# A change to a kernel

A Trainium2 kernel in raw Bass. Each change is traced through the code before it is run; then its result is given, and at the end why.

## The inputs

From the reference program:

~~~python
kernel_name = 'mk_xattn_ffn_d2_seqx_r8_2e4a65'
~~~

The reference program's inputs, by name, type and shape:

~~~text
x: float32 [16, 128, 128]
ctx_768: float32 [16, 128, 96]
L0_xattn_wq: float32 [128, 128]
L0_xattn_bq: float32 [128]
L0_xattn_wk: float32 [96, 128]
L0_xattn_bk: float32 [128]
L0_xattn_wv: float32 [96, 128]
L0_xattn_bv: float32 [128]
L0_xattn_wo: float32 [128, 128]
L0_xattn_bo: float32 [128]
L0_ffn_gate_w: float32 [8, 128]
L0_ffn_We: float32 [8, 128, 128]
L1_xattn_Wq: float32 [128, 1024]
L1_xattn_Wk: float32 [96, 1024]
L1_xattn_Wv: float32 [96, 1024]
L1_xattn_Wo: float32 [1024, 128]
L1_xattn_bo: float32 [128]
L1_xattn_q_down: float32 [128, 32]
L1_xattn_q_up: float32 [32, 1024]
L1_xattn_q_alpha: float32 [1]
L1_xattn_k_down: float32 [96, 32]
L1_xattn_k_up: float32 [32, 1024]
L1_xattn_k_alpha: float32 [1]
L1_xattn_v_down: float32 [96, 32]
L1_xattn_v_up: float32 [32, 1024]
L1_xattn_v_alpha: float32 [1]
L1_xattn_o_down: float32 [1024, 32]
L1_xattn_o_up: float32 [32, 128]
L1_xattn_o_alpha: float32 [1]
L1_xattn_Wk_ipa: float32 [96, 1024]
L1_xattn_Wv_ipa: float32 [96, 1024]
L1_ffn_router_w1: float32 [128, 128]
L1_ffn_router_w2: float32 [128, 16]
L1_ffn_w1: float32 [16, 128, 256]
L1_ffn_w2: float32 [16, 128, 256]
L1_ffn_w3: float32 [16, 256, 128]
~~~

## The kernel

This version passes the check below. Parts that the changes do not touch are left out, as marked.

~~~python
from contextlib import ExitStack
import concourse.bass as bass
from concourse import mybir
F32 = mybir.dt.float32
BF16 = mybir.dt.bfloat16
I32 = mybir.dt.int32
ALU = mybir.AluOpType
ACT = mybir.ActivationFunctionType
X = mybir.AxisListType.X
B, S, D = 16, 128, 128
C = 96
H = 16
# ... lines 13 to 29 left out
def after(eng, sem, value):
    if not isinstance(value, int) or value >= 1:
        eng.wait_ge(sem, value)
def there(b):
    return not isinstance(b, int) or 0 <= b < B
def there_expert(e):
    return not isinstance(e, int) or e < E1
def build_program(nc, T, out):
    with ExitStack() as ctx:
# ... lines 39 to 42 left out
        banks = ctx.enter_context(nc.psum_tensor("bank", [128, 8, BANK], F32))
        bank = [banks[:, n, :] for n in range(8)]
# ... lines 45 to 59 left out
        class Arena:
# ... lines 61 to 63 left out
            def again(self, first=0, end=None):
                self.at, self.end = first, end or self.size
            def take(self, shape, dt=F32):
# ... lines 67 to 71 left out
                assert self.at + words <= self.end, (self.at + words, self.end)
# ... lines 73 to 81 left out
        xT = sb("xT", [128, 2, 128])
# ... lines 83 to 118 left out
        lg = work.take([128, 4, E0])
# ... lines 120 to 185 left out
        ew_last = [work.take([128, words]) for e in range(4)]
        ohw_1 = work.take([128, 8, 2, 128])
        eo_1 = work.take([128, 4, 2, D])
        ctx_flat = ctx_all[:, :, :].rearrange("p b c -> p (b c)")
        ew_all = ew_first + [ctx_flat[:, words * e:words * e + words] for e in range(2)] + ew_early + ew_last
        xT4s = (xT4_early, xT4)
        xn_half, xgT = (xn_0, xn_1), (xgT_0, xgT_1)
        probs = sb("probs", [128, 2, 128])
        ex_max = sb("ex_max", [128, 2, 1])
        ex_sum = sb("ex_sum", [128, 2, 1])
        top = sb("top", [128, 2, CAP])
        top_at = sb("top_at", [128, 2, CAP], mybir.dt.uint32)
        top_at_f = sb("top_at_f", [128, 2, CAP])
        slot = sb("slot", [128, 2, 2, 2, E1])
        tok_i = sb("tok_i", [128, 1], I32)
        tok = sb("tok", [128, 1])
        e_mask = sb("e_mask", [128, E1])
        b_mask = sb("b_mask", [128, HB])
        b_pick = sb("b_pick", [128, HB], BF16)
        block = ctx.enter_context(nc.Block())
        made = named(sem, "made", "ext consts vm ident hmask masks cols bias_w bias_p bias")
        got = named(sem, "got", "x0 x1 x2 x3 ctx0 ctx1 ctx2 ctx3 qkv0 attn0 ffn0 attn1 route ew_first ew_ctx ew_early ew_last")
        x_in, ctx_in = (got.x0, got.x1, got.x2, got.x3), (got.ctx0, got.ctx1, got.ctx2, got.ctx3)
        ln = named(sem, "ln", "stats mv veps rstd")
        A = named(sem, "a", "ctx_tr cT xn xb tr xT qkv q_sb q_bf k_sb vm km qm smax maxed negT negT_sb "
                            "score exp pv rsum o proj x_new stats")
        F = named(sem, "f", "gate_tr gateT lower xn tr xT logit step ex ya yb ys0 ys1 sum x_new stats")
        W = named(sem, "w", "turned downT alpha ctx made taken added")
        Z = named(sem, "z", "xn xb tr xT q q_sb k0 k1 k0_sb k1_sb ki v v_sb vi0 vi1 score ipa_max maxed ipa_exp ipa_step ipa_p "
                            "exp sum rsum norm turned p_sb p_odd o o_sb proj x_new stats")
        R = named(sem, "r", "wide count tok picks xn tr xT hid th h logit max ex step topx top turned slot")
        G = named(sem, "g", "told oh got xg")
        X1 = named(sem, "x", "gv tanh a h eo eo_sb ohw")
        Y = named(sem, "y", "part sum x_new stored")
        def down_rows(n):
            return slice(0, RANK) if n == 0 else slice(C, C + RANK)
        FOLD_BANK = (0, 4, 5, 6, 0, 4, 0, 1, 2, 3, 0)
        KEYS_TAKEN, VALUES_TAKEN, IPA_K_TAKEN, ALL_TAKEN = 2, 4, 5, 7
        QUERIES_ADDED, ALL_ADDED = 2, 4
        HEAD_STEPS = 12
        FILL = 2
        LAST_TURNS = B - 2
        SPARE = 13
        def spare(b):
            return FILL <= b < SPARE
        def negmax_to(b):
            return TURN0[:, 128:256] if spare(b) else OUT0[:, 256:384]
        def project_to(b):
            return TURN0[:, 0:128] if spare(b) else OUT0[:, 384:512]
        def p_copied(t, n):
            done = CH * min(t, LAST_TURNS) + 2 * max(t - LAST_TURNS, 0) + n + 1
            if t < LAST_TURNS:
# ... lines 238 to 244 stand in the diff
        def dve_residual(dve, Z, t, add):
            dve.tensor_tensor(x_all[:, t, :], add, x_all[:, t, :], ALU.add).then_inc(Z.x_new, 1)
            dve.wait_ge(Z.x_new, t + 1)
        def dve_stats(dve, Z, t):
            dve.bn_stats(stats[:, t, :], x_all[:, t, :]).then_inc(Z.stats, 1)
        def own_blocks(c):
            at = CH * 128 * (c % 5)
            wide = vm_flat[:, at:at + CH * (128 + D0)].rearrange("p (g n) -> p g n", g=CH)
            return wide[:, :, 0:128].rearrange("p g (i n) -> p g i n", i=4)[:, :, :, 0:D0]
        def rw2_of(b):
            return rw2_wide[:, 128 * (b % 8):128 * (b % 8) + 128]
        def up_weights(e, n, c):
            return ew_all[e % E1][:, F1 * n + 128 * c:F1 * n + 128 * c + 128]
        def down_weights(e, c):
            return ew_all[e % E1][:, 2 * F1 + D * c:2 * F1 + D * c + D]
        def weights_of(e):
            return (got.ew_first, 4) if e < 4 else (got.ew_ctx, 2) if e < 6 else (got.ew_early, 6) if e < 12 else (got.ew_last, 4)
        def eo_of(e):
            return eo_0[:, e, :, :] if e < E1 else eo_1[:, e % 4, :, :]
        def ohw_of(e):
            return ohw_0[:, e, :, :] if e < E1 else ohw_1[:, e % 8, :, :]
        def halves(b_):
            return b_[:, :].rearrange("p (n t) -> p n t", n=2)
        FIRST_GATHERED = (7, 6, 7, 6, 0, 1, 2, 3)
        def told_in(b):
            return FIRST_GATHERED[b] if b < HB else b % 2
        def got_in(b):
            return FIRST_GATHERED[b] if b < HB else 2 + b % 2
        @block.sync
        def _(sp):
            for n in range(4):
                part = slice(4 * n, 4 * n + 4)
                sp.dma_start(x_all[:, part, :], T["x"][part, :, :].rearrange("b s d -> s b d")).then_inc(x_in[n], 16)
                sp.dma_start(ctx_all[:, part, :], T["ctx_768"][part, :, :].rearrange("b s c -> s b c")).then_inc(ctx_in[n], 16)
            for w, rows, name in ((wq1, D, "Wq"), (wk1, C, "Wk"), (wv1, C, "Wv")):
                sp.dma_start(w[0:rows, :], T["L1_xattn_" + name]).then_inc(got.attn1, 16)
            sp.dma_start(wo1[:, :, :], T["L1_xattn_Wo"].rearrange("(c p) n -> p c n", p=128)).then_inc(got.attn1, 16)
            sp.dma_start(bias1[:, :], T["L1_xattn_bo"].rearrange("(a n) -> a n", a=1).broadcast_to((128, D))).then_inc(got.attn1, 16)
            for n, name in enumerate("qkvo"):
                sp.dma_start(alpha[:, n:n + 1], T[f"L1_xattn_{name}_alpha"].rearrange("(a n) -> a n", a=1)
                             .broadcast_to((128, 1))).then_inc(got.attn1, 16)
            for n, (name, rows) in enumerate((("q", D), ("k", C), ("v", C))):
                sp.dma_start(down[0:rows, n, :], T[f"L1_xattn_{name}_down"]).then_inc(got.attn1, 16)
                sp.dma_start((up_q[:, :], wk1[C:C + RANK, :], wv1[C:C + RANK, :])[n], T[f"L1_xattn_{name}_up"])\
                    .then_inc(got.attn1, 16)
            sp.dma_start(down_o[:, :, :], T["L1_xattn_o_down"].rearrange("(c p) r -> p c r", p=128)).then_inc(got.attn1, 16)
            sp.dma_start(up_o[:, :], T["L1_xattn_o_up"]).then_inc(got.attn1, 16)
            sp.dma_start(wki[:, :], T["L1_xattn_Wk_ipa"]).then_inc(got.attn1, 16)
            sp.dma_start(wvi[:, :], T["L1_xattn_Wv_ipa"]).then_inc(got.attn1, 16)
            sp.dma_start(we[:, :, :], T["L0_ffn_We"].rearrange("e d m -> d e m")).then_inc(got.ffn0, 16)
            sp.wait_ge(A.x_new, B)
            sp.dma_start(rw1[:, :], T["L1_ffn_router_w1"]).then_inc(got.route, 16)
            sp.dma_start(rw2[:, :], T["L1_ffn_router_w2"]).then_inc(got.route, 16)
            def expert_weights(first, end):
                for e in range(first, end):
# ... lines 300 to 323 left out
        def _(pool):
# ... lines 325 to 336 left out
            pool.tensor_copy(ext[:, :, :], ident[:, 0:C].unsqueeze(1).broadcast_to((128, 2, C))).then_inc(made.ext, 1)
            pows = 0
            def rstds(first, end):
# ... lines 340 to 342 left out
                pool.tensor_tensor(rstd[:, first:end, 0], veps[:, first:end], minus_half[:, first:end], ALU.pow)\
# ... lines 344 to 356 left out
            own_rows = own_row[:, :].unsqueeze(2).broadcast_to(wide0)
            pool.wait_ge(made.masks, 1)
            pool.wait_ge(made.cols, 2 * CH)
            def round0(b):
# ... lines 361 to 368 left out
                if there(c):
                    pool.wait_ge(A.k_sb, c + 1)
                    after(pool, A.smax, 2 * (c - 2))
                    pool.tensor_tensor(km0[:, c % 3, :, :], k0T[:, c % 4, :].unsqueeze(1).broadcast_to(wide0), own_rows,
# ... lines 373 to 375 left out
                    pool.tensor_tensor(qm0[:, c % 4, :, :], q0T[:, c % 2, :].unsqueeze(1).broadcast_to(wide0), own_rows,
# ... lines 377 to 397 left out
            def norm(b, n):
                pool.wait_ge(Z.rsum, CH * b + n + 1)
                part = p1[:, b % 2, n, :, 0:ORG]
                pool.tensor_tensor(part, part, rsum1[:, b % 2, CH * n:CH * n + CH].unsqueeze(2).broadcast_to((128, CH, ORG)),
# ... lines 402 to 415 left out
            def tables():
# ... lines 417 to 425 left out
                pool.tensor_scalar(rw2_wide[:, :].rearrange("p (b n) -> p b n", b=8)[:, :, 0:E1],
                                   rw2[:, :].unsqueeze(1).broadcast_to((D, 8, E1)), 0.5, None, ALU.mult).then_inc(R.wide, 1)
# ... lines 428 to 460 left out
        def _(dve):
            means, powers = 0, 0
            def variances(stats_done, count, first, end):
                nonlocal means, powers
                dve.wait_ge(stats_done, count)
                for b in range(first, end):
                    dve.bn_aggr(mv[:, b, :], stats[:, b, :]).then_inc(ln.mv, 1)
                means += end - first
                dve.wait_ge(ln.mv, means)
                dve.tensor_scalar(veps[:, first:end], mv[:, first:end, 1], EPS, None, ALU.add).then_inc(ln.veps, 1)
                powers += 1
                return powers
            def first_statistics(first, end, loaded):
                dve.wait_ge(loaded, 16)
                for b in range(first, end):
                    dve_stats(dve, ln, b)
                return variances(ln.stats, end, first, end)
# ... lines 478 to 486 left out
            dve.tensor_copy(pick0[:, :, :], first_row[:, :].unsqueeze(2).broadcast_to((128, CH, 128))).then_inc(made.masks, 1)
# ... lines 488 to 492 left out
            def product_input():
                dve.wait_ge(got.qkv0, 16 * 6)
                dve.tensor_copy(bv0_wide[:, :], bv0[:, :].broadcast_to((128, 128))).then_inc(made.bias_w, 1)
# ... lines 496 to 503 left out
            def normalize(to, first, end, rstds_done, done):
                dve.wait_ge(ln.rstd, rstds_done)
                for b in range(first, end):
# ... lines 507 to 509 left out
                dve.wait_ge(A.smax, 2 * m + pair + 1)
                after(dve, A.negT, m - 1)
                to = negmax0[:, m % 2, :].rearrange("p (i r) -> p i r", i=4)[:, 2 * pair:2 * pair + 2, 0:CH]
                dve.tensor_reduce(to, MAX0.rearrange("p i (g n) -> p i g n", g=CH), X, ALU.max, negate=True)\
                    .then_inc(A.maxed, 1)
            def turned0(n):
                dve.wait_ge(A.negT, n + 1)
                dve.tensor_copy(negmax0T[:, n % 2, :], negmax_to(n - 1)).then_inc(A.negT_sb, 1)
            def residual0(y):
                dve.wait_ge(A.proj, y + 1)
                dve.wait_ge(A.xb, y + 1)
                dve.tensor_tensor(x_all[:, y, :], project_to(y + 2), x_all[:, y, :], ALU.add).then_inc(A.x_new, 1)
            def round0(b):
                n, m, t, y = b + 1, b + 2, b - 1, b - 2
                if -3 <= b <= -1:
                    rstd_at["first", b] = first_statistics(4 * (b + 4), 4 * (b + 5), x_in[b + 4])
                if b < FILL:
                    if there(y):
                        dve.wait_ge(A.proj, y + 1)
                    if there(n):
                        turned0(n)
                    if there(y):
                        residual0(y)
                    if there(m):
                        maxima0(m, 0)
                else:
                    if there(m):
                        maxima0(m, 0)
                    if there(n):
                        dve.wait_ge(A.negT, n + 1)
                    if there(y):
                        residual0(y)
                    if there(n):
                        turned0(n)
                    if there(m):
                        maxima0(m, 1)
                if there(y):
                    dve.wait_ge(A.x_new, y + 1)
                    dve_stats(dve, A, y)
                if b <= -2 or b % 4 == 3 and b < 8:
                    dve.wait_ge(ln.rstd, rstd_at["first", (b + 1) // 4 - 3] if b > -2 else 1)
                if there(b + 5):
                    xn0_of(b + 5)
                if b < FILL and there(m):
                    maxima0(m, 1)
                if there(t):
                    dve.wait_ge(A.pv, t + 1)
                    dve.reciprocal(rsum0[:, t % 2, :], OUT0[:, 128:256]).then_inc(A.rsum, 1)
                    dve.wait_ge(A.rsum, t + 1)
                    dve.tensor_tensor(o0T[:, t % 2, :], OUT0[:, 0:128], rsum0[:, t % 2, :], ALU.mult).then_inc(A.o, 1)
            steps = 0
            def step(ins):
                nonlocal steps
# ... lines 563 to 572 stand in the diff
            each, pairs = (128, 4, E0), (128, 4, E0, E0)
            def head_logits(j, got_l):
                dve.wait_ge(F.logit, j + 1)
# ... lines 576 to 590 stand in the diff
                step(dve.reciprocal(wsum[:, :], wsum[:, :]))
# ... lines 592 to 597 stand in the diff
                after(dve, F.x_new, g - 1)
                dve.tensor_tensor(ys[:, g % 2, half:E0, :], blocks(got_y),
                                  ffn_w[:, g % 8, half:E0].unsqueeze(2).broadcast_to((128, half, D)), ALU.mult)\
                    .then_inc(F.ys1, 1)
            def ffn_statistics(g):
                dve.wait_ge(F.x_new, g + 1)
                dve_stats(dve, F, g)
                rstd_at["batch", g] = variances(F.stats, g + 1, g, g + 1)
            def xn1_of(b):
                dve.wait_ge(ln.rstd, rstd_at["batch", b])
                after(dve, Z.tr, b - 1)
                dve_xn(dve, Z, b, b % 2)
            def added(s, n):
                to = (wq1[:, 512 * n:512 * n + 512], wo1[:, 4 * n:4 * n + 4, :].rearrange("p c n -> p (c n)"))[s >= 9]
                dve.wait_ge(W.made, s + 1)
                dve.tensor_tensor(to, bank[FOLD_BANK[s]][:, :], to, ALU.add).then_inc(W.added, 1)
            def shifted(b, n):
                got_s = blocks(bank[n])
                part = slice(CH * n, CH * n + CH)
                dve.wait_ge(Z.score, CH * b + n + 1)
                dve.tensor_reduce(ipa_max[:, b % 2, part], got_s[:, :, ORG:S], X, ALU.max).then_inc(Z.ipa_max, 1)
                dve.tensor_reduce(negmax1[:, b % 2, part], got_s[:, :, 0:ORG], X, ALU.max, negate=True)
                dve.wait_ge(Z.ipa_max, CH * b + n + 1)
                dve.tensor_tensor(ipa_s[:, b % 2, part, :], got_s[:, :, ORG:S],
                                  ipa_max[:, b % 2, part].unsqueeze(2).broadcast_to((128, CH, IPA)), ALU.subtract).then_inc(Z.maxed, 1)
            def turned(t, n):
                if t >= LAST_TURNS and n % 2 == 1:
                    return
                dve.wait_ge(Z.turned, CH * t + n + 1)
                dve.tensor_copy(p1T[:, CH * n:CH * n + CH, :], blocks(bank[(4, 6, 5, 4)[n]])).then_inc(Z.p_sb, 1)
            def summed(b, n):
                dve.wait_ge(Z.exp, CH * b + n + 1)
                part = slice(CH * n, CH * n + CH)
                dve.tensor_reduce(sums1[:, b % 2, part], p1[:, b % 2, n, :, 0:ORG], X, ALU.add).then_inc(Z.sum, 1)
                dve.wait_ge(Z.sum, CH * b + n + 1)
                dve.reciprocal(rsum1[:, b % 2, part], sums1[:, b % 2, part]).then_inc(Z.rsum, 1)
            def ipa_norm(b):
                dve.wait_ge(Z.ipa_exp, b + 1)
                dve.tensor_reduce(ipa_sum[:, b % 2, :], ipa_s[:, b % 2, :, :], X, ALU.add).then_inc(Z.ipa_step, 1)
                dve.wait_ge(Z.ipa_step, b * 2 + 1)
                dve.reciprocal(ipa_sum[:, b % 2, :], ipa_sum[:, b % 2, :]).then_inc(Z.ipa_step, 1)
                dve.wait_ge(Z.ipa_step, b * 2 + 2)
                dve.tensor_tensor(p1[:, b % 2, :, :, ORG:S].rearrange("p n c j -> p (n c) j"), ipa_s[:, b % 2, :, :],
                                  ipa_sum[:, b % 2, :].unsqueeze(2).broadcast_to((128, H, IPA)), ALU.mult)\
                    .then_inc(Z.ipa_p, 1)
            def picks():
                dve.tensor_reduce(e_mask[:, :], ident[:, :].rearrange("p (b e) -> p e b", b=HB), X, ALU.add).then_inc(R.picks, 1)
                dve.tensor_reduce(b_mask[:, :], ident[:, :].rearrange("p (b e) -> p b e", b=HB), X, ALU.add).then_inc(R.picks, 1)
                dve.wait_ge(R.picks, 2)
                dve.tensor_copy(b_pick[:, :], b_mask[:, :]).then_inc(R.picks, 1)
            def hidden(g):
                got_h = blocks(bank[7 if g < 2 else 2 * (g - 2)])
                dve.wait_ge(R.th, g + 1)
# ... lines 651 to 660 left out
                dve.tensor_reduce(ex_max[:, h, :], got_l[:, 0:128], X, ALU.max, negate=True).then_inc(R.max, 1)
            def probabilities(h):
                dve.wait_ge(R.ex, h + 1)
                routing(dve.tensor_reduce(ex_sum[:, h, :], probs[:, h, :], X, ALU.add))
                routing(dve.reciprocal(ex_sum[:, h, :], ex_sum[:, h, :]))
                routing(dve.tensor_scalar(probs[:, h, :], probs[:, h, :], ex_sum[:, h, :], None, ALU.mult))
            def eight(h, n):
                part = slice(8 * n, 8 * n + 8)
                routing(dve.max(top[:, h, part], probs[:, h, :]))
                routing(dve.max_index(top_at[:, h, part], top[:, h, part], probs[:, h, :]))
                if n < CAP // 8 - 1:
                    routing(dve.match_replace(probs[:, h, :], top[:, h, part], probs[:, h, :], -1.0))
            def places(h):
                wide = (128, E1, CAP)
                routing(dve.tensor_copy(top_at_f[:, h, :], top_at[:, h, :]))
                dve.wait_ge(R.picks, 3)
                after(dve, G.told, HB * h)
                dve.tensor_tensor(topx[:, :, :], top_at_f[:, h, :].unsqueeze(1).broadcast_to(wide),
                                  e_mask[:, :].unsqueeze(2).broadcast_to(wide), ALU.mult).then_inc(R.topx, 1)
            def slot_weights(h):
                routing(dve.tensor_reduce(ex_sum[:, h, :], top[:, h, :], X, ALU.add))
                routing(dve.tensor_scalar(ex_sum[:, h, :], ex_sum[:, h, :], 1e-9, None, ALU.add))
                routing(dve.reciprocal(ex_sum[:, h, :], ex_sum[:, h, :]))
                dve.tensor_scalar(top[:, h, :], top[:, h, :], ex_sum[:, h, :], None, ALU.mult).then_inc(R.top, 1)
            def slots_taken(h):
                dve.wait_ge(R.turned, h + 1)
                dve.tensor_copy(slot[:, h, :, :, :].rearrange("p w k e -> p (w k e)"), bank[1 - h][:, 0:4 * E1]).then_inc(R.slot, 1)
            def onehot(b):
                dve.wait_ge(G.told, b + 1)
                after(dve, G.got, b - 1)
                if b == 0:
                    dve.wait_ge(R.tok, 2)
                dve.tensor_scalar(oh[:, b % 2, :, :].rearrange("p e s -> p (e s)"), bank[told_in(b)][:, :], tok[:, :], None,
                                  ALU.is_equal).then_inc(G.oh, 1)
            def round1(b):
                f, t, g = b + 1, b - 1, b + 4
                if there(b):
                    shifted(b, 0)
                if there(t):
                    turned(t, 0)
                if b == B:
                    onehot(5)
                if there(b):
                    shifted(b, 1)
                if there(t):
                    turned(t, 1)
                if b == 15:
                    onehot(0)
                if there(b):
                    summed(b, 0)
                if head_of(b):
                    head_logits(head_of(b), bank[7])
                if b == 13:
# ... lines 714 to 721 stand in the diff
                    hidden(0)
                if there(t):
                    turned(t, 2)
                if b == 15:
                    onehot(1)
                if b == B:
                    onehot(6)
                if there(b):
                    shifted(b, 3)
                if there(f):
                    dve.wait_ge(Z.k0, f + 1)
                    dve.tensor_copy(k1T[:, f % 2, 0:4, 0:ORG], bank[6][:, 0:4 * ORG].rearrange("p (c n) -> p c n", c=4))\
                        .then_inc(Z.k0_sb, 1)
                if there(t):
                    turned(t, 3)
                if b == 13:
                    probabilities_max(0, bank[7])
                if b == 14:
                    eight(0, 2)
                if b == 15:
                    onehot(2)
                if b == B:
                    onehot(7)
                if there(g):
                    weighted(g, bank[7])
                if there(b):
                    summed(b, 1)
                if b == 15:
                    onehot(3)
                if there(b):
# ... lines 752 to 759 stand in the diff
                    picks()
                if b == 13:
                    probabilities(0)
                    eight(0, 0)
                if b == 14:
                    eight(0, 3)
                    places(0)
                if b == 15:
                    onehot(4)
                if b == B:
                    normalize(xn_half[1], HB, 12, rstd_at["half", 1], R.xn)
                    normalize(xn_half[1], 12, B - 1, rstd_at["half", 2], R.xn)
                if there(t):
                    dve.wait_ge(Z.proj, t + 1)
                    dve.wait_ge(Z.xb, t + 1)
                    dve_residual(dve, Z, t, bank[7][:, 0:D])
                    dve_stats(dve, Z, t)
                if b == 9:
                    rstd_at["half", 0] = variances(Z.stats, HB, 0, HB)
                if b in (10, 11):
                    normalize(xn_half[0], 4 * (b - 10), 4 * (b - 9), rstd_at["half", 0], R.xn)
                if b == 13:
                    rstd_at["half", 1] = variances(Z.stats, 12, HB, 12)
                if b == 14:
# ... lines 784 to 791 stand in the diff
                    added(9, 0)
                    added(10, 1)
            for b in range(-4, B + 2):
                if b == 14:
                    head_logits(0, bank[0])
                round0(b)
                if b == -4:
                    product_input()
                if b == -3:
                    products_taken()
                if b in (5, 9, 13, 17):
                    rest = variances(A.stats, b - 1, b - 5, b - 1) if b < 17 else None
                    rstd_at["group", (b - 5) // 4] = rest
                if b == 12:
                    head_input(0)
                if b == 14:
                    head_weights(0)
                if b >= 15:
                    weighted(b - 15, bank[3])
                if b == 16:
                    head_input(1)
                if b == 17:
                    added(4, 0)
                    added(5, 1)
                if b >= 16:
                    ffn_statistics(b - 16)
                    xn1_of(b - 16)
            rstd_at["group", 3] = variances(A.stats, B, B - 4, B)
            for b in range(-1, B + 1):
                round1(b)
            rest = variances(Z.stats, B, B - 1, B)
            def gated(e, c):
                got_gv = halves(bank[4 + c])
                dve.wait_ge(X1.tanh, 2 * e + c + 1)
                dve.scalar_tensor_tensor(a_all[:, c, :], tanhs[:, c, :], 1.0, got_gv[:, 0, :], ALU.add, ALU.mult).then_inc(X1.a, 1)
                dve.wait_ge(X1.a, 2 * e + c + 1)
                after(dve, X1.eo, e - 1)
                dve.tensor_tensor(hs[:, e % 2, c, :], a_all[:, c, :], got_gv[:, 1, :], ALU.mult).then_inc(X1.h, 1)
            def residual(h, k):
                dve.wait_ge(Y.sum, h + 1)
                part = x_all[:, HB * h + 4 * k:HB * h + 4 * k + 4, :]
                dve.tensor_tensor(part, banks[:, 0:4, 128 * k:128 * k + 128], part, ALU.add).then_inc(Y.x_new, 1)
            for e in range(2 * E1):
                gated(e, 0)
                if e == 0:
                    normalize(xn_half[1], B - 1, B, rest, R.xn)
                gated(e, 1)
                if e == 0:
                    slots_taken(0)
                if e in (2, 3):
                    hidden(e)
                if e == 4:
                    probabilities_max(1, bank[3])
# ... lines 845 to 863 left out
        def _(act):
# ... lines 865 to 870 left out
            act.dma_start(bias0[:, :], T["L0_xattn_bo"].rearrange("(a n) -> a n", a=1).broadcast_to((128, D))).then_inc(got.attn0, 16)
            act.preload_act_table(ACT.Exp)
            act.wait_ge(made.vm, 1)
            def round0(b):
# ... lines 875 to 882 left out
                if there(a):
                    act.wait_ge(A.tr, a + 1)
                    act.activation(xT[:, a % 2, :], TURN0[:, 0:128], ACT.Copy).then_inc(A.xT, 1)
# ... lines 886 to 900 left out
            def head_turned(j, got_x):
                act.wait_ge(F.tr, j + 1)
                after(act, F.yb, 4 * (j - 1))
                act.activation(xT0[:, 4 * (j % 2):4 * (j % 2) + 4, :], blocks(got_x), ACT.Copy).then_inc(F.xT, 1)
# ... lines 905 to 923 left out
                        .then_inc(W.downT, 1)
            def down_o_turned(n):
                act.wait_ge(W.turned, 2 + n)
                act.activation(downT[:, 1 + 4 * n:5 + 4 * n, :], blocks(bank[5 + n], RANK), ACT.Copy,
                               scale=alpha[0:RANK, 3:4]).then_inc(W.downT, 1)
            def take(s):
                act.wait_ge(W.made, s + 1)
                got_w = bank[FOLD_BANK[s]]
                if s < 4:
                    w, n = (wk1, wv1)[s // 2], s % 2
                    to, got_w = w[0:C, 512 * n:512 * n + 512], got_w[0:C, :]
                elif s == 6:
                    to, got_w = ipa_kT[:, :, :, :], got_w[:, :].rearrange("p (c b j) -> p c b j", c=8, b=B)
                else:
                    to, got_w = ipa_v[:, 512 * (s - 7):512 * (s - 7) + 512], got_w[0:B * IPA, :]
                act.activation(to, got_w, ACT.Copy).then_inc(W.taken, 1)
            def powers(b, n):
                act.wait_ge(Z.maxed, CH * b + n + 1)
                for c in range(CH):
                    ins = act.activation(p1[:, b % 2, n, c, 0:ORG], blocks(bank[n])[:, c, 0:ORG], ACT.Exp,
                                         bias=negmax1[:, b % 2, CH * n + c:CH * n + c + 1])
                ins.then_inc(Z.exp, 1)
            def queries(f, n):
                act.wait_ge(Z.q, 2 * f + n + 1)
                act.activation(q1T[:, f % 2, 4 * n:4 * n + 4, :], blocks(bank[5 - n]), ACT.Copy,
                               scale=D1 ** -0.5).then_inc(Z.q_sb, 1)
            def outputs(t, n):
                act.wait_ge(Z.o, 2 * t + n + 1)
                act.activation(o1T[:, 4 * n:4 * n + 4, :], blocks(bank[5 - n]), ACT.Copy).then_inc(Z.o_sb, 1)
            def values(f, n):
                act.wait_ge(Z.v, 2 * f + n + 1)
                act.activation(v1[0:ORG, f % 2, 512 * n:512 * n + 512], bank[5 + n][0:ORG, :], ACT.Copy).then_inc(Z.v_sb, 1)
            def turned(t, n):
                act.wait_ge(Z.turned, CH * t + n + 1)
                act.activation(p1T[:, CH * n:CH * n + CH, :], blocks(bank[(4, 6, 5, 4)[n]]), ACT.Copy).then_inc(Z.p_odd, 1)
            def inputs(b):
                act.wait_ge(Z.tr, b + 1)
                act.activation(xT[:, b % 2, :], bank[7][:, 0:128], ACT.Copy).then_inc(Z.xT, 1)
            def route_turned(g):
                act.wait_ge(R.tr, g + 1)
                after(act, R.hid, g - 1)
                act.activation(xT4s[g % 2][:, :, :], blocks(bank[7 if g < 2 else 2 * (g - 2)]), ACT.Copy).then_inc(R.xT, 1)
            def route_tanh(g):
                act.wait_ge(R.hid, g + 1)
                after(act, R.h, g)
                act.activation(tanhs4[:, :, :], blocks(bank[7 if g < 2 else 2 * (g - 2)]), ACT.Tanh, scale=0.5).then_inc(R.th, 1)
            def route_powers(h, got_l):
                act.wait_ge(R.max, h + 1)
                act.activation(probs[:, h, :], got_l[:, 0:128], ACT.Exp, bias=ex_max[:, h, :]).then_inc(R.ex, 1)
            def gathered(b):
                act.wait_ge(G.got, b + 1)
                act.activation(xgT[b // HB][:, b % HB, :, :], bank[got_in(b)][:, :].rearrange("p (e s) -> p e s", e=E1), ACT.Copy)\
# ... lines 976 to 985 stand in the diff
                    route_tanh(1)
                if there(f):
                    queries(f, 0)
                if there(b):
                    powers(b, 1)
                if b == 15:
                    turned(t, 1)
                if there(f):
                    queries(f, 1)
                if b == 12:
                    route_tanh(0)
                if there(g):
                    weighted(g, bank[7])
                if there(b):
                    powers(b, 2)
                if b == 15:
                    gathered(0)
                if there(b):
                    powers(b, 3)
                if b == 15:
                    turned(t, 3)
                    gathered(1)
                if b == B:
                    gathered(4)
                    turned(t, 1)
                    gathered(5)
                    turned(t, 3)
                if there(b):
                    act.activation(ipa_s[:, b % 2, :, :], ipa_s[:, b % 2, :, :], ACT.Exp).then_inc(Z.ipa_exp, 1)
                if head_of(b):
                    head_powers(head_of(b))
                if there(t):
                    outputs(t, 0)
                if b == 12:
                    route_turned(1)
                if b == 13:
                    route_powers(0, bank[7])
                if b == 15:
                    gathered(2)
                if b == B:
                    gathered(6)
                if b == -1:
                    take(6)
                if there(f):
                    act.wait_ge(Z.k1, f + 1)
                    act.activation(k1T[:, f % 2, 4:8, 0:ORG], bank[6][:, 0:4 * ORG].rearrange("p (c n) -> p c n", c=4), ACT.Copy)\
                        .then_inc(Z.k1_sb, 1)
                if b == -1:
                    take(7)
                    take(8)
                if there(t):
                    outputs(t, 1)
# ... lines 1038 to 1096 left out
        def _(pe):
# ... lines 1098 to 1146 left out
            def round0(b):
# ... lines 1148 to 1150 left out
                after(pe, A.xT, min(a, B))
# ... lines 1152 to 1158 left out
                if there(c):
                    pe.wait_ge(A.xT, c + 1)
                    pe.wait_ge(A.cT, c // 4 + 1)
                    pe.matmul(TURN0[:, 256:384], wk0[:, :], cT_all[:, c, :], start=True, stop=True)
                    pe.matmul(TURN0[:, 128:256], wq0[:, :], xT[:, c % 2, :], start=True, stop=True)
# ... lines 1164 to 1174 left out
                else:
# ... lines 1176 to 1180 left out
                    if spare(b):
                        pe.wait_ge(A.xT, min(a + 1, B))
# ... lines 1183 to 1196 left out
            def head_logits(j, to):
                pe.wait_ge(F.xT, j + 1)
# ... lines 1199 to 1252 left out
            def queries(f, n, freed, count):
                pe.wait_ge(Z.xT, f + 1)
                after(pe, freed, count)
                for c in range(4):
                    part = slice(512 * n + 128 * c, 512 * n + 128 * c + 128)
                    mm = pe.matmul(blocks(bank[5 - n])[:, c, :], wq1[:, part], xT[:, f % 2, :], start=True, stop=True)
# ... lines 1259 to 1274 left out
                        mm = pe.matmul(blocks(bank[5 - n])[D1 * odd:D1 * odd + D1, c, :], v1[:, t % 2, D1 * h:D1 * h + D1],
                                       p1T[:, CH * (2 * n + odd) + c, :], start=True, stop=True)
                mm.then_inc(Z.o, 1)
            def values(f, n, freed, count):
                after(pe, freed, count)
                pe.matmul(bank[5 + n][0:ORG, :], cT_all[:, f, 0:ORG], wv1[0:C, 512 * n:512 * n + 512], start=True, stop=True)\
                    .then_inc(Z.v, 1)
            def inputs(b):
                pe.wait_ge(Z.xn, b + 1)
                pe.transpose(bank[7][:, 0:128], xn[:, b % 2, :], ident[:, :]).then_inc(Z.tr, 1)
            def route_turn(g, to):
                pe.wait_ge(R.xn, 4 * g + 4)
                for k in range(4):
                    mm = pe.transpose(blocks(to)[:, k, :], xn_half[g // 2][:, 4 * (g % 2) + k, :], ident[:, :])
                mm.then_inc(R.tr, 1)
            def route_hidden(g, to):
                pe.wait_ge(R.xT, g + 1)
                pe.matmul(to[:, :], rw1[:, :], xT4s[g % 2][:, :, :], start=True, stop=True).then_inc(R.hid, 1)
            def route_logits(h, to):
                pe.wait_ge(R.h, 2 * h + 2)
                pe.wait_ge(R.wide, 2)
                for b in range(HB):
                    mm = pe.matmul(to[:, 0:128], rw2_of(b), hT4[:, b // 4, b % 4, :], start=(b == 0), stop=(b == HB - 1))
                mm.then_inc(R.logit, 1)
            by_row = ident[:, :].rearrange("p (k n e) -> p n k e", k=2, n=4)
            def turn_slots(h, to):
                pe.wait_ge(R.top, h + 1)
                for w, what in enumerate((top_at_f, top)):
                    for n in range(4):
                        mm = pe.matmul(to[32 * n:32 * n + 32, 2 * E1 * w:2 * E1 * w + 2 * E1], what[:, h, :], by_row[:, n, :, :],
                                       start=True, stop=True)
                mm.then_inc(R.turned, 1)
            def tell(b, freed, count):
                pe.wait_ge(R.topx, b // HB + 1)
                after(pe, freed, count)
                pe.matmul(bank[told_in(b)][:, :], b_pick[:, b % HB:b % HB + 1].broadcast_to((128, 128)),
                          topx[:, :, :].rearrange("p e s -> p (e s)"), start=True, stop=True).then_inc(G.told, 1)
            def gather(b):
                pe.wait_ge(G.oh, b + 1)
                if b >= HB:
                    after(pe, G.xg, b - 1)
                pe.matmul(bank[got_in(b)][:, :], xn_half[b // HB][:, b % HB, :], oh[:, b % 2, :, :].rearrange("p e s -> p (e s)"),
                          start=True, stop=True).then_inc(G.got, 1)
            def round1(b):
                f, t, g, j = b + 1, b - 1, b + 4, head_of(b)
                if b == 0:
                    pe.wait_ge(W.taken, ALL_TAKEN)
                    pe.wait_ge(W.added, ALL_ADDED)
                if there(b):
                    scores(b, 0)
                if there(t):
                    turn(t, 0, Z.o_sb, 2 * t)
                if b == B:
# ... lines 1328 to 1333 stand in the diff
                if b == 13:
                    route_hidden(1, bank[7])
                if b == 15:
                    tell(0, Z.x_new, t)
                if there(f):
                    queries(f, 0, Z.v_sb, 2 * f - 1)
                if there(t):
                    if b == B:
                        pe.wait_ge(G.xg, 4)
                    turn(t, 1, Z.v_sb, 2 * min(f, B))
                if b == B:
                    tell(6, Z.exp, CH * 15 + 3)
                    tell(7, Z.exp, CH * 15 + 4)
                if j:
                    head_logits(j, bank[7])
                if there(f):
                    queries(f, 1, *((Z.p_sb, CH * t + 1) if there(t) else (Z.q_sb, 2 * f)))
                if b == 12:
                    route_hidden(0, bank[7])
                if there(g):
                    if j:
                        pe.wait_ge(F.step, HEAD_STEPS * j + 1)
                    ffn(g, 0, bank[7])
                if there(b):
                    scores(b, 1)
                if there(t):
                    turn(t, 2, *((Z.q_sb, 2 * f + 1) if there(f) else (Z.v_sb, 2 * B - 1)))
                if b == B:
                    gather(5)
                if b == 15:
                    gather(0)
                    tell(1, *p_copied(t, 1))
                if there(f):
                    keys(f, 0, *((Z.p_sb, CH * t + 2) if there(t) else (Z.v_sb, 2 * f)))
                if b == -1:
                    pe.wait_ge(W.added, QUERIES_ADDED)
                    fold(6)
                if there(t):
                    turn(t, 3, *((Z.q_sb, 2 * f + 2) if there(f) else p_copied(t, 0)))
                if b == 13:
                    route_logits(0, bank[7])
                if b == 15:
                    gather(1)
                    tell(2, G.xg, 1)
                if there(g):
                    pe.wait_ge(F.ys0, g + 1)
                    ffn(g, 1, bank[7])
                if there(t):
                    outputs(t, 0, *p_copied(t, 2))
                if b == 12:
                    pe.wait_ge(R.h, 1)
                    route_turn(1, bank[7])
                if b == 15:
# ... lines 1387 to 1405 left out
                if b == 12:
                    pe.wait_ge(R.xT, 2)
# ... lines 1408 to 1418 left out
                if there(t):
                    pe.wait_ge(Z.o_sb, 2 * t + 2)
                    after(pe, Z.xT, min(b + 3, B))
# ... lines 1422 to 1475 left out
            pe.wait_ge(Z.xT, 1)
# ... lines 1477 to 1501 left out
            def combine(e, k, first, last):
                for n in range(4):
                    rows = slice(32 * n, 32 * n + 32)
                    mm = pe.matmul(bank[n][:, 128 * k:128 * k + 128], ohw_of(e)[rows, k, :], eo_of(e)[rows, k, :],
                                   start=first, stop=last)
                return mm
            def part(first, end):
                pe.wait_ge(X1.eo_sb, end)
                pe.wait_ge(X1.ohw, end)
                after(pe, Y.x_new, 2)
                for e in range(first, end):
                    for k in range(2):
                        mm = combine(e, k, e == E1 and k == 0, e == 2 * E1 - 1 and k == 1)
                mm.then_inc(Y.sum if end == 2 * E1 else Y.part, 1)
# ... lines 1516 to 1571 left out
~~~

## The check

Each version is built for the chip and then run in the instruction-level simulator with its race detector on. The run must end, and the outputs must be finite and agree with the reference within bounds. A version can fail by a data race, a semaphore race, a deadlock, NaN or inf, wrong values, a read of memory that it has not written, or a refusal by the build. The simulator fills memory that was never written with NaN and refuses most reads of bytes that still belong to an earlier tile. The race detector takes semaphore waits and drains, with what follows from them, as order. Queue order serves between TensorE's matmuls and transposes, except in the row-tile case below; on another engine it does not order a compute instruction's write after an earlier compute instruction's read, whatever the distance. It also counts as data races, when nothing orders them, two engines on one PSUM bank and 32-partition quadrant, reads included; two matmuls from different row tiles of one tiling mode into one bank and quadrant; and two Pool instructions in which different Q7 cores both read or both write the same 16 partitions, the cores being counted from each operand's start partition. A wait on an engine's compute instruction covers its earlier compute instructions. Most reads of SBUF or PSUM bytes last written under another tensor's name are refused, padding included.

## Change 1, to the kernel above

~~~diff
--- before.py
+++ after.py
@@ -238,7 +238,7 @@
                 return Z.p_sb, done
             return (Z.p_odd, 2 * (t - LAST_TURNS) + n // 2 + 1) if n % 2 else (Z.p_sb, done - n // 2)
         def head_of(b):
-            return (b + 5) // 4 if (b + 5) % 4 == 0 and b <= 7 else None
+            return {-1: 1, 1: 2, 5: 3}.get(b)
         def dve_xn(dve, Z, b, u):
             dve.tensor_scalar(xn[:, u, :], x_all[:, b, :], mv[:, b, 0:1], rstd[:, b, :],
                               ALU.subtract, ALU.mult).then_inc(Z.xn, 1)
@@ -563,10 +563,10 @@
                 steps += 1
                 ins.then_inc(F.step, 1)
                 dve.wait_ge(F.step, steps)
-            def head_input(j):
+            def head_input(j, first=0, end=4):
                 dve.wait_ge(ln.rstd, rstd_at["group", j])
                 after(dve, F.tr, j)
-                for k in range(4):
+                for k in range(first, end):
                     b = 4 * j + k
                     dve.tensor_scalar(xn0[:, k, :], x_all[:, b, :], mv[:, b, 0:1], rstd[:, b, :],
                                       ALU.subtract, ALU.mult).then_inc(F.xn, 1)
@@ -576,15 +576,17 @@
                 step(dve.tensor_copy(lg[:, :, :], got_l[:, 0:4 * E0].rearrange("p (b e) -> p b e", b=4)))
                 step(dve.tensor_reduce(top0[:, :], lg[:, :, :], X, ALU.max))
                 step(dve.tensor_tensor(ew[:, :, :], lg[:, :, :], top0[:, :].unsqueeze(2).broadcast_to(each), ALU.subtract))
-            def head_weights(j):
-                mine = lg[:, :, :].unsqueeze(3).broadcast_to(pairs)
-                other = lg[:, :, :].unsqueeze(2).broadcast_to(pairs)
+            mine = lg[:, :, :].unsqueeze(3).broadcast_to(pairs)
+            other = lg[:, :, :].unsqueeze(2).broadcast_to(pairs)
+            def head_ties():
                 step(dve.tensor_tensor(tie[:, :, :, :], other, mine, ALU.is_ge))
                 step(dve.tensor_tensor(tie[:, :, :, :], tie[:, :, :, :], lower[:, :, :].unsqueeze(1).broadcast_to(pairs),
                                        ALU.mult))
+            def head_beats():
                 step(dve.tensor_tensor(beat[:, :, :, :], other, mine, ALU.is_gt))
                 step(dve.tensor_tensor(beat[:, :, :, :], beat[:, :, :, :], tie[:, :, :, :], ALU.max))
                 step(dve.tensor_reduce(nbeat[:, :, :], beat[:, :, :, :], X, ALU.add))
+            def head_shares(j):
                 dve.wait_ge(F.ex, j + 1)
                 step(dve.scalar_tensor_tensor(ew[:, :, :], nbeat[:, :, :], 1.5, ew[:, :, :], ALU.is_lt, ALU.mult))
                 step(dve.tensor_reduce(wsum[:, :], ew[:, :, :], X, ALU.add))
@@ -592,6 +594,10 @@
                 to = ffn_w[:, 4 * (j % 2):4 * (j % 2) + 4, :]
                 after(dve, F.ys0, 4 * (j - 1))
                 step(dve.tensor_tensor(to, ew[:, :, :], wsum[:, :].unsqueeze(2).broadcast_to(each), ALU.mult))
+            def head_weights(j):
+                head_ties()
+                head_beats()
+                head_shares(j)
             def weighted(g, got_y):
                 half = E0 // 2
                 dve.wait_ge(F.yb, g + 1)
@@ -714,8 +720,14 @@
                     hidden(1)
                 if b == 14:
                     eight(0, 1)
+                if b in (4, 8):
+                    head_shares((b + 4) // 4)
                 if there(b + 3) and b >= 0:
                     ffn_statistics(b + 3)
+                if b in (2, 6):
+                    head_ties()
+                if b in (3, 7):
+                    head_beats()
                 if there(b):
                     shifted(b, 2)
                 if b == 12:
@@ -752,8 +764,8 @@
                     summed(b, 2)
                     summed(b, 3)
                     ipa_norm(b)
-                if head_of(b):
-                    head_weights(head_of(b))
+                if b == -1:
+                    head_weights(1)
                 if there(b + 3) and b < 0:
                     ffn_statistics(b + 3)
                 if b == 9:
@@ -784,8 +796,10 @@
                     slot_weights(0)
                 if b == 15:
                     rstd_at["half", 2] = variances(Z.stats, B - 1, 12, B - 1)
-                if b in (2, 6):
-                    head_input((b + 6) // 4)
+                if b in (-1, 3):
+                    head_input((b + 9) // 4, 0, 2)
+                if b in (0, 4):
+                    head_input((b + 8) // 4, 2, 4)
                 if there(b + 3):
                     xn1_of(b + 3)
                 if b == -1:
@@ -976,10 +990,10 @@
                     .then_inc(G.xg, 1)
             def round1(b):
                 f, t, g = b + 1, b - 1, b + 4
-                if there(b):
-                    powers(b, 0)
                 if head_of(b):
                     head_turned(head_of(b), bank[7])
+                if there(b):
+                    powers(b, 0)
                 if b == 12:
                     route_turned(0)
                 if b == 13:
@@ -1328,6 +1342,7 @@
                     gather(4)
                 after(pe, Z.x_new, t)
                 if j:
+                    after(pe, Z.xT, b + 2)
                     head_turn(j, bank[7])
                 if b == 12:
                     route_turn(0, bank[7])
~~~

### Trace

1. Hunks in order.
- `head_of` becomes `{-1: 1, 1: 2, 5: 3}`. Heads 2 and 3 move from rounds 3 and 7 to rounds 1 and 5, touching bank 7, F.tr, F.xT, F.logit, F.step and F.ex.
- `head_input` gains `first, end`, selecting slices of `xn0`.
- `head_weights` splits into `head_ties`, `head_beats` and `head_shares`. `mine` and `other` become shared views of `lg`.
- In DVE `round1`, shares run at b=4 and 8, ties at 2 and 6, beats at 3 and 7. The whole `head_weights(1)` stays at b=-1.
- `head_input` runs in halves at b=-1/0 and 3/4, instead of whole at 2/6.
- On ACT, `head_turned` goes ahead of `powers(b, 0)`.
- PE gains `after(pe, Z.xT, b + 2)` before `head_turn`.

2. Indices. `head_input((b + 9) // 4, 0, 2)`: b=-1 gives 2, b=3 gives 3. `(b + 8) // 4`: b=0 gives 2, b=4 gives 3. `head_shares((b + 4) // 4)`: b=4 gives 2, b=8 gives 3. Each head gets its four slices before its turn: head 2 by the end of round 0 and head 3 by the end of round 4, against turns in rounds 1 and 5.

3. Does the step count still match `HEAD_STEPS = 12`? `head_logits` has 3 steps, ties 2, beats 3 and shares 4 (gate, sum, reciprocal, product): 12. Head 2 takes 25-27 at b=1, 28-29 at b=2, 30-32 at b=3, 33-36 at b=4. Head 3 starts with 37 at b=5 and ends with 48 at b=8. The DVE order never mixes two heads, so the PE wait `HEAD_STEPS * j + 1` (25 in round 1, 37 in round 5) still names the copy into `lg`.

4. Scratch life. `lg` of head 2 is last read by `head_beats` at b=3 and rewritten at b=5. `ew` and `nbeat` are last read in shares at b=4; `ew` is rewritten at b=5 and `nbeat` at b=7. Each step ends in `dve.wait_ge(F.step, steps)`, which covers the earlier DVE reads, so these rewrites are ordered. Shares of head 3 now end in round 8 instead of 7. Whether arena bytes are reused that early depends on lines left out.

5. `xn0`. Is head 1's copy overwritten at b=-1 before its transpose has read it? `after(dve, F.tr, j)` with j=2 needs two heads turned; PE turns head 1 in round -1. That turn depends on head 1's input, produced earlier at round0 b=16, and not on this point of the DVE queue. For j=3 at b=3, F.tr reaches 3 in round 1. Closed.

6. Are the inputs ready and not yet altered? `rstd_at["group", 2]` is set at round0 b=13 and group 3 after that loop, both before any `round1`. Head 2 reads `x_all` rows 8-11 at b=-1/0, where `ffn_statistics` handles g = 2 and 3. Head 3 reads rows 12-15 at b=3/4, where it handles 6 and 7. Their own FFN residuals and new `mv` come later: g=8 is multiplied in round 4, g=12 in round 8.

7. `xT0`. ACT writes half `j % 2` after F.yb ≥ `4 * (j - 1)`. For j=2 at b=1 that is 4, meaning g=0..3, and g=3 runs in round -1. For j=3 at b=5 it is 8, and g=7 runs in round 3. The FFN meanwhile reads the other half: g=5 in round 1, g=9 in round 5. No early overwrite.

8. `ffn_w`. Shares of head 2 write slots 0-3 after F.ys0 ≥ 4; the DVE's own reads of g=0..3 lie before earlier step waits. Slots 4-7 follow at b=8 after F.ys0 ≥ 8. The first consumer of head 2 is g=8 in round 4: the DVE's `weighted(8, bank[7])` stands after `head_shares(2)`, which ends in a step wait. ACT's wait in `weighted` is in lines left out, but the semaphore meaning it could use, 36 for head 2, is unchanged by step 3.

9. Bank 7 at the new rounds. What orders `head_turn` in round 1? `after(pe, Z.x_new, t)` has t=0, so `after` emits no wait: no residual has read bank 7 yet. The last ACT reader in round 0 is `inputs(2)`, which copies `bank[7][:, 0:128]` and raises Z.xT to 3. The new line waits for `b + 2` = 3, which closes exactly that. In round 5 it waits for 7, and Z.x_new ≥ 4 also covers the residual of batch 3, read by DVE in round 4.

10. What of the DVE's read of bank 7 in `weighted(4)` in round 0? The transpose `inputs(2)` itself overwrites that bank later in round 0, so its gate lies with lines left out; `head_turn` follows that transpose on the PE queue. PE writes among themselves rest on TensorE queue order.

11. Can the new Z.xT wait hang? `queries(f, 0)` in the same round already waits `Z.xT, f + 1` = b+2, a few lines later. The only ACT items between round start and `queries(f, 0)` are `head_turned`, `powers` and route steps, none of them `inputs`. So ACT's `inputs(b + 1)` is issued before this round, for b=-1 as well. The wait merely moves earlier.

12. ACT order. `head_turned` now blocks `powers(b, 0)` until PE turns the head. Before that turn PE does `scores(b, 0)`, `turn(t, 0, Z.o_sb, 2 * t)` and the Z.x_new wait, all resting on work of the previous round: Z.o_sb 0 in round 1, 8 in round 5. The printed part asks nothing of `powers(b, 0)`. No cycle.

13. Cycle through F.step 25 in round 1? PE holds `ffn(5, 0)` and then `scores(1, 1)` until the DVE copies the logits. Ahead of that copy the DVE runs `shifted(1, 0)`, `shifted(1, 1)` and `summed(1, 0)`. If `shifted(1, 1)` needed the call `scores(1, 1)`, this would hang. But PE's calls with n = 0, 1 appear to cover two of the four score banks each, as `outputs` does with `2 * n + odd`. The body of `scores` is left out, so this pairing is inferred. `summed(1, 0)` needs `powers(1, 0)`, which step 12 frees.

14. F.ex. `head_powers(2)` runs in ACT round 1, after the subtraction (step 27), and shares wait for F.ex ≥ 3 in round 4. It needs nothing from ties or beats by its data, but its wait is left out. At b=4 shares come before `shifted(4, 2)`; ACT's `weighted(8)` stands before `powers(4, 2)`, so both queues agree. `ffn_statistics(7)` follows and its producers belong to round 3.

15. Operands and names. `mine` and `other` are views of `lg`, which is allocated outside, and `pairs` is defined just above them. The instructions themselves keep their engines, shapes and dtypes. No bytes are added.

16. Weighing. No failing order appears in the printed lines. The riskiest new access is PE's transpose into bank 7 in round 1, where the residual wait is absent; `after(pe, Z.xT, b + 2)` closes it. What remains is hidden, such as ACT's waits in `head_powers` and `weighted`, the gate of the `inputs(2)` transpose, the pairing inside `scores`, and arena reuse near round 8. The forecast is a pass.

Verdict before the run: it passes the check (chance of passing: 84 in 100).

### Result

The version passed the check. It also gave the right result on a Trainium2 chip.

## Why change 1 passed

A near version failed with a data race:

~~~text
PsumBankConflict: PSUM bank conflict (core 0): PE WRITE(bank) and the earlier Activation READ(bank) both use PSUM bank 7, partitions 0-31, and nothing orders them: the earlier instruction is Activation instruction #190 and engine PE is only synchronized with Activation instructions through #189.
Prior Instruction I-3327 : ACT Activation wait:S[z_tr]>=3 out=[dt.float32@xT_set:[[256, 128], [1, 128]]] in=[dt.float32@bank_set+3584:[[4096, 128], [1, 128]], 0, 1, 0] func=ActivationFunctionType.Copy  update:S[z_xT]++1
[cut]
~~~

From that version to this one:

~~~diff
--- before.py
+++ after.py
@@ -1343,4 +1343,5 @@
                 after(pe, Z.x_new, t)
                 if j:
+                    after(pe, Z.xT, b + 2)
                     head_turn(j, bank[7])
                 if b == 12:
~~~

Moving head 2 to round 1 (`{-1: 1, 1: 2, 5: 3}`) is the delicate place. PE's `head_turn(j, bank[7])` overwrites bank 7, which ACT's `inputs(2)` has just read into `xT`. The existing gate, `after(pe, Z.x_new, t)`, has t=0 there, and `after` emits nothing for a value below 1. The added `after(pe, Z.xT, b + 2)` waits for 3, the increment of exactly that copy.

The near version differs only by that line. Its message names a PE write to bank 7 against ACT instruction #190, which waits `S[z_tr]>=3` and increments `S[z_xT]`: that is `inputs(2)`. PE was synchronized with ACT only through #189, one instruction short.

Before the change head 2 turned in round 3. The protection there was likely the wait printed under `if there(t):`, `after(pe, Z.xT, min(b + 3, B))`: in round 2 it asks for 5, covering `inputs(4)`. Round 0 has no t, so it skips that wait and round 1 lost the cover. In round 5 the same line of round 4 already asks for 7.

The deciding rule comes from the check's text and the message: two engines on one PSUM bank and quadrant need order, reads included. The PSUM skill page gives the same hazard on silicon.

The trace in hindsight. Step 9 decided it: it found that `after(pe, Z.x_new, t)` is empty in round 1, named `inputs(2)` as the last ACT reader, and matched it to Z.xT 3; the near version's message confirms that pair. Recounted: 3 + 2 + 3 + 4 = 12 steps, and head 2 ends at step 36.

Steps 4, 8, 10, 13 and 14 leaned on left-out lines: arena reuse, ACT's waits in `weighted` and `head_powers`, the gate of the `inputs(2)` transpose, and the pairing inside `scores`, which step 13 inferred. The pass settles that these cause no failure under the check; the separate chip run gave the right result.

To carry over. When work on a shared PSUM bank moves to an earlier round of a pipelined loop, evaluate each inherited wait at the new round: a threshold may fall to zero and a guarded wait of the round before may be skipped, leaving the last reader unordered.
